# A change to a kernel

A Trainium2 kernel in Tile. Each change is traced through the code before it is run; then its result is given, and at the end why.

## The inputs

From the reference program:

~~~python
kernel_name = 'mk_adaln_attn_ffn_d1_seqx_r4_f3e687'
~~~

The reference program's inputs, by name, type and shape:

~~~text
x: float32 [4, 512, 512]
fside_BxSxS_0: float32 [4, 512, 512]
cond_512: float32 [4, 128]
L0_cond_w: float32 [512]
L0_cond_u: float32 [512]
L0_attn_Wq: float32 [512, 2048]
L0_attn_Wk: float32 [512, 2048]
L0_attn_Wv: float32 [512, 2048]
L0_attn_Wo: float32 [2048, 512]
L0_attn_betas: float32 [1, 16, 1, 128]
L0_cond2_w: float32 [512]
L0_cond2_u: float32 [512]
L0_ffn_W1: float32 [2048, 512]
L0_ffn_W2: float32 [512, 2048]
L0_ffn_W3: float32 [2048, 512]
~~~

## The kernel

This version passes the check below.

~~~python
import math
from contextlib import ExitStack, nullcontext
import concourse.bass as bass
import concourse.tile as tile
from concourse import mybir
from concourse._compat import with_exitstack
F32 = mybir.dt.float32
FR = mybir.dt.float32r
AF = mybir.ActivationFunctionType
ALU = mybir.AluOpType
AX = mybir.AxisListType
PSUM = bass.MemoryType.PSUM
DRAM = bass.MemoryType.DRAM
P = 128
NB, T, C = 4, 512, 512
NC = C // P
H = 16
NG = H // 2
NS = T // P
HID = 2048
DQ = 32
NH = HID // P
EXP30 = math.exp(30.0)
BIG = 3e38
EXP_LN_SET = 6
NJ = 16
NI = P // NJ
HB = 8
LATER = 150
GH = 2
STEP = 2
@with_exitstack
def tile_block(
    ctx: ExitStack,
    tc: tile.TileContext,
    xT: bass.AP,
    xB: bass.AP,
    fT: bass.AP,
    condT: bass.AP,
    cw: bass.AP,
    betas: bass.AP,
    wqk: bass.AP,
    wv: bass.AP,
    wo: bass.AP,
    w13: bass.AP,
    w2: bass.AP,
    had: bass.AP,
    eyes: bass.AP,
    mask: bass.AP,
    outT: bass.AP,
):
    nc = tc.nc
    V, S, G = nc.vector, nc.scalar, nc.gpsimd
    class Queue:
        fixed, last = False, None
        def put(self, r):
            if self.fixed and self.last is not None:
                tc.add_manual_dep(
                    r.ins,
                    self.last.name,
                    mybir.DependencyInfo(mybir.DependencyClass.NoSync, mybir.DependencyReason.DATA),
                    reason="order of the products",
                )
            self.last = r.ins
            return r
        def matmul(self, *a, **k):
            return self.put(nc.tensor.matmul(*a, **k))
        def transpose(self, *a, **k):
            return self.put(nc.tensor.transpose(*a, **k))
    PE = Queue()
    scale = 1.0 / math.sqrt(P)
    def dma(out, in_):
        return nc.sync.dma_start(out=out, in_=in_)
    class later:
        def __init__(self, n):
            self.n = n
        def __enter__(self):
            self.p = tc.cur_priority
            tc.cur_priority = self.p + self.n
        def __exit__(self, *a):
            tc.cur_priority = self.p
    S.add_instruction(
        mybir.InstLoadActFuncSet(
            name=nc.get_next_instruction_name(), engine=S.engine, ins=[], outs=[], act_func_set_id=EXP_LN_SET
        )
    )
    const = ctx.enter_context(tc.tile_pool(name="const", bufs=1))
    dram = ctx.enter_context(tc.tile_pool(name="park", bufs=1, space=DRAM))
    park2 = dram.tile([NB, P, NC, 2, NS, P // 2], F32, name="park2")
    parka = dram.tile([NB, P, NC, T], F32, name="parka")
    parkx = dram.tile([NB, P, NC, T], F32, name="parkx")
    parky = dram.tile([NB, P, NC, T], F32, name="parky")
    parkw = dram.tile([NH, P, C // DQ, DQ], F32, name="parkw")
    parkh = dram.tile([C // DQ, P, NH, DQ], F32, name="parkh")
    parkb = dram.tile([2, H * P], F32, name="parkb")
    condt = const.tile([P, NB], F32, name="condt")
    dma(condt, condT)
    cws = const.tile([P, 4, NC], F32, name="cws")
    dma(cws, cw)
    eye = const.tile([P, 2, P], F32, name="eye")
    dma(eye, eyes)
    ident, perm = eye[:, 0, :], eye[:, 1, :]
    masks = const.tile([P, P], F32, name="masks")
    dma(masks, mask)
    mz0 = const.tile([P, P + 1], F32, name="mz0")
    V.memset(mz0[:, 0:P], 0.0)
    V.memset(mz0[:, P : P + 1], -1.0 / P)
    def sigmoid(out, in_):
        S.activation(out, in_, AF.Exp, scale=-1.0)
        V.tensor_scalar(out, out, 1.0, None, ALU.add)
        V.reciprocal(out, out)
    tf = const.tile([P, NB], F32, name="tf")
    cb = const.tile([P, NB], F32, name="cb")
    hb = const.tile([P, NB], F32, name="hb")
    dec = const.tile([P, 2, NB, NC], F32, name="dec")
    rest = const.tile([P, 2, NB, NC], F32, name="rest")
    with tc.tile_pool(name="ini", bufs=1) as ini, tc.tile_pool(
        name="inip", bufs=1, space=PSUM
    ) as inip:
        ones = ini.tile([P, P], F32, name="ones")
        V.memset(ones, 1.0)
        ps = inip.tile([P, NB], F32, name="ps_tf")
        PE.matmul(ps, ones, condt, start=True, stop=True)
        sigmoid(tf, ps)
        row = ini.tile([16, P], F32, name="row")
        dma(row, betas)
        sg = ini.tile([16, P], F32, name="sg")
        sigmoid(sg, row)
        ng = ini.tile([16, P], F32, name="ng")
        om = ini.tile([16, P], F32, name="om")
        V.tensor_scalar(ng, sg, -1.0, None, ALU.mult)
        V.tensor_scalar(om, sg, -1.0, 1.0, ALU.mult, ALU.add)
        dma(parkb[0].rearrange("(h v) -> h v", v=P), ng)
        dma(parkb[1].rearrange("(h v) -> h v", v=P), om)
        V.tensor_scalar(cb, tf, -0.2, -0.8, ALU.mult, ALU.add)
        V.tensor_scalar(hb, tf, 0.5, 0.5, ALU.mult, ALU.add)
        ew = ini.tile([P, 2, NC], F32, name="ew")
        S.activation(ew, cws[:, 0:2, :], AF.Exp)
        S.activation(ew, ew, AF.Exp, scale=-1.0)
        for i in range(2):
            for b in range(NB):
                V.tensor_scalar(dec[:, i, b, :], ew[:, i, :], hb[:, b : b + 1], None, ALU.mult)
        lo = ini.tile([P, 2, NB, NC], F32, name="lo")
        V.tensor_scalar(lo, dec, -1.0, 1.0, ALU.mult, ALU.add)
        V.scalar_tensor_tensor(rest, dec, 1.0, lo, ALU.add, ALU.mult)
    def split(hi, lo, src, eng_hi, eng_lo):
        if eng_hi is S:
            S.copy(hi, src)
        else:
            eng_hi.tensor_copy(hi, src)
        eng_lo.tensor_tensor(lo, src, hi.bitcast(F32), ALU.subtract)
    attn = ExitStack()
    apool = attn.enter_context(tc.tile_pool(name="acts", bufs=1))
    cpool = attn.enter_context(tc.tile_pool(name="cond", bufs=1))
    def wkv(pool, b, c, which, done):
        dcol = dec[:, which, b, c : c + 1]
        d_bc = dcol.to_broadcast([P, T])
        kt = pool.tile([P, T], F32, name="kt")
        dma(kt, fT[b, :, c, :])
        e = pool.tile([P, T], F32, name="e")
        S.activation(e, kt, AF.Exp)
        eu = pool.tile([P, T], F32, name="eu")
        mark = S.activation(eu, kt, AF.Exp, bias=cws[:, 2 + which, c : c + 1])
        V.tensor_scalar(e, e, EXP30, None, ALU.min)
        ev = pool.tile([P, T], F32, name="ev")
        G.tensor_tensor(ev, e, kt, ALU.mult)
        last = pool.tile([P, 2], F32, name="last")
        for n, x in enumerate((e, ev)):
            V.tensor_tensor_scan(x, d_bc, x, 0.0, ALU.mult, ALU.add)
            V.tensor_tensor(last[:, n : n + 1], x[:, T - 1 : T], dcol, ALU.mult)
            S.mul(x, x, rest[:, which, b, c : c + 1])
            V.tensor_tensor_scan(x[:, ::-1], d_bc, x[:, ::-1], last[:, n : n + 1], ALU.mult, ALU.add)
        if pool is cpool:
            V.tensor_scalar(eu, eu, EXP30, None, ALU.min)
            G.tensor_tensor(e, e, eu, ALU.add)
            G.tensor_tensor(eu, eu, kt, ALU.mult)
        else:
            V.scalar_tensor_tensor(e, eu, EXP30, e, ALU.min, ALU.add)
            V.scalar_tensor_tensor(eu, eu, EXP30, kt, ALU.min, ALU.mult)
        G.tensor_tensor(ev, ev, eu, ALU.add)
        done(ev, e, eu, kt)
        return mark.ins
    def ratio(num, den, y, b):
        S.activation(y, den, AF.Ln)
        S.activation(y, y, AF.Exp, scale=-1.0)
        G.tensor_tensor(den, den, y, ALU.mult)
        V.scalar_tensor_tensor(y, den, 2.0, y, ALU.subtract, ALU.mult)
        V.scalar_tensor_tensor(num, num, cb[:, b : b + 1], y, ALU.mult, ALU.mult)
    def cond1(pool, b, c, done):
        def fin(num, den, y, kt):
            xt = kt if pool is cpool else pool.tile([P, T], F32, name="xt")
            dma(xt, xT[b, :, c, :])
            S.activation(xt, xt, AF.Exp, scale=-1.0)
            G.tensor_scalar(xt, xt, 1.0, 1.0, ALU.add, ALU.mult)
            V.scalar_tensor_tensor(den, den, 1e-8, xt, ALU.max, ALU.mult)
            V.tensor_scalar(den, den, BIG, None, ALU.min)
            ratio(num, den, y, b)
            done(num)
        return wkv(pool, b, c, 0, fin)
    def cond2_pre(pool, b, c):
        def fin(num, den, y, kt):
            V.tensor_scalar(den, den, 1e-8, BIG, ALU.max, ALU.min)
            ratio(num, den, y, b)
            nv = num.rearrange("p (s half r) -> p s half r", s=NS, half=2)
            for half in range(2):
                dma(park2[b - b % 2 + half, :, c, b % 2], nv[:, :, half, :])
        return wkv(pool, b, c, 1, fin)
    def w2_products(pool, ps_pool, hads, q):
        raw = pool.tile([P, NH, DQ], F32, name="w2raw")
        dma(raw, w2[q])
        ps = ps_pool.tile([P, NH, DQ], F32, name="big")
        nc.tensor.matmul(ps, hads, raw, start=True, stop=True)
        a = pool.tile([P, NH, DQ], F32, name="w2out")
        S.mul(a, ps, 1.0 / math.sqrt(HID))
        dma(parkh[q], a)
    def w2_sums(q):
        a = cpool.tile([P, NH, DQ], F32, name="kt")
        dma(a, parkh[q])
        o = cpool.tile([P, NH, DQ], F32, name="ev")
        for st in range(4):
            s = 1 << st
            av = a.rearrange("p (n two s) d -> p n two (s d)", two=2, s=s)
            ov = o.rearrange("p (n two s) d -> p n two (s d)", two=2, s=s)
            G.tensor_tensor(ov[:, :, 0], av[:, :, 0], av[:, :, 1], ALU.add)
            G.tensor_tensor(ov[:, :, 1], av[:, :, 0], av[:, :, 1], ALU.subtract)
            a, o = o, a
        dma(parkw[:, :, q, :].rearrange("j p d -> p j d"), a)
    wp = attn.enter_context(tc.tile_pool(name="w", bufs=1))
    jp = attn.enter_context(tc.tile_pool(name="job", bufs=2))
    rp = attn.enter_context(tc.tile_pool(name="raw", bufs=1))
    pbig = attn.enter_context(tc.tile_pool(name="pbig", bufs=3, space=PSUM))
    psml = attn.enter_context(tc.tile_pool(name="psml", bufs=1, space=PSUM))
    def load_split(src, name, bufs):
        hi = wp.tile([P, 1024], FR, name=name + "hi", bufs=bufs)
        lo = wp.tile([P, 1024], FR, name=name + "lo", bufs=bufs)
        for i in range(4):
            cols = bass.ts(i, T // 2)
            raw = rp.tile([P, T // 2], F32, name="raw", bufs=4)
            dma(raw, src[:, cols])
            split(hi[:, cols], lo[:, cols], raw, V, G)
        return hi, lo
    def load_group(g):
        ws = {}
        def qk(i):
            w = load_split(wqk[2 * g + i].rearrange("p a c k -> p (a c k)"), "qk", 3)
            ws[f"qk{i}"] = [t.rearrange("p (a c k) -> p a c k", a=2, c=NC) for t in w]
        qk(0)
        w = load_split(wv[g].rearrange("p c k -> p (c k)"), "v", 1)
        ws["v"] = [t.rearrange("p (c k) -> p c k", c=NC) for t in w]
        qk(1)
        for i, n in enumerate(("nbe", "omb")):
            t = wp.tile([P, 2 * P], F32, name=n, bufs=2)
            dma(t, parkb[i : i + 1, 256 * g : 256 * g + 256].to_broadcast([P, 256]))
            ws[n] = t.rearrange("p (h v) -> p h v", h=2)
        return ws
    def three(ps, pairs, first=True, last=True):
        n = 3 * len(pairs)
        i = 0
        for (lh, ll), (rh, rl) in pairs:
            for l, r in ((lh, rh), (lh, rl), (ll, rh)):
                PE.matmul(ps, l, r, start=first and i == 0, stop=last and i == n - 1)
                i += 1
    def values(ws, ahi, alo, out):
        vt = jp.tile([P, NS, 2, P + 1], F32, name="vt")
        vs = jp.tile([P, NS, 2, P], F32, name="vs")
        out += [vt, vs]
        G.memset(vt[:, :, :, P : P + 1], -1.0)
        whi, wlo = ws["v"]
        for tp in range(NS // 2):
            ps = pbig.tile([P, 2, 2, P], F32, name="big")
            for i in range(2):
                tsl = bass.ts(2 * tp + i, P)
                for c in range(NC):
                    three(
                        ps[:, i].rearrange("p h v -> p (h v)"),
                        [((ahi[:, c, tsl], alo[:, c, tsl]), (whi[:, c, :], wlo[:, c, :]))],
                        first=c == 0,
                        last=c == NC - 1,
                    )
                    if (i, c) in ((0, 2), (1, 1)):
                        yield
            S.copy(vt[:, 2 * tp : 2 * tp + 2, :, 0:P], ps)
            G.tensor_tensor(
                vs[:, 2 * tp : 2 * tp + 2],
                vt[:, 2 * tp : 2 * tp + 2, :, 0:P],
                ws["omb"][:, None, :, :].to_broadcast([P, 2, 2, P]),
                ALU.mult,
            )
            yield
    def project(ws, i, which, ahi, alo, out):
        whi, wlo = ws[f"qk{i}"]
        ps = pbig.tile([P, T], F32, name="big")
        for c in range(NC):
            for n, (l, r) in enumerate(((whi, ahi), (whi, alo), (wlo, ahi))):
                k = 3 * c + n
                PE.matmul(ps, l[:, which, c, :], r[:, c, :], start=k == 0, stop=k == 3 * NC - 1)
                if k in (3, 7):
                    yield
        full = jp.tile([P, T], F32, name="qk"[which] + "T")
        S.copy(full, ps)
        part = slice(P, T) if which == 0 else slice(0, T - P)
        sg = jp.tile([P, T - P], F32, name="qk"[which] + "s", bufs=3)
        S.activation(sg, full[:, part], AF.Exp)
        V.tensor_scalar(sg, sg, 1.0, None, ALU.min)
        V.scalar_tensor_tensor(sg, full[:, part], 1.0, sg, ALU.add, ALU.max)
        out += [full, sg.rearrange("p (s t) -> p s t", t=P)]
        yield
    def attend(ws, i, vt, vs, kT, ks, qT, qs, ohi, olo):
        yield
        sc = psml.tile([P, NS, P], F32, name="sc")
        for s in range(NS):
            PE.matmul(sc[:, s, :], qT[:, bass.ts(s, P)], kT[:, bass.ts(s, P)], start=True, stop=True)
        pr = jp.tile([P, NS, P], F32, name="pr")
        V.tensor_tensor(pr, sc, masks[:, None, :].to_broadcast([P, NS, P]), ALU.add)
        mx = jp.tile([P, NS], F32, name="mx")
        V.reduce_max(mx, pr, axis=AX.X)
        V.tensor_scalar(mx, mx, -scale, None, ALU.mult)
        sm = jp.tile([P, NS], F32, name="sm")
        for s in range(NS):
            S.activation(
                pr[:, s, :], pr[:, s, :], AF.Exp, bias=mx[:, s : s + 1], scale=scale, accum_out=sm[:, s : s + 1]
            )
        V.reciprocal(sm, sm)
        V.tensor_tensor(pr, pr, sm[:, :, None].to_broadcast([P, NS, P]), ALU.mult)
        kn_ps = psml.tile([P, NS - 1, P], F32, name="tr")
        for s in range(NS - 1):
            PE.transpose(kn_ps[:, s, :], ks[:, s, :], ident)
        kn = jp.tile([P, NS - 1, P], F32, name="kn")
        S.copy(kn, kn_ps)
        yield
        mem = mz0
        ams = []
        for s in range(NS):
            if s > 0:
                n = 2 if s < NS - 1 else 1
                qk_ps = psml.tile([P, 2, P + 1], F32, name="qk")
                if n == 2:
                    PE.matmul(qk_ps[:, 1, :], ks[:, s, :], mem, start=True, stop=True)
                PE.matmul(qk_ps[:, 0, :], qs[:, s - 1, :], mem, start=True, stop=True)
                rd = jp.tile([P, 2], F32, name="rd")
                V.reciprocal(rd[:, 0:n], qk_ps[:, 0:n, P])
                if n == 2:
                    V.scalar_tensor_tensor(
                        vt[:, s, i, 0:P], qk_ps[:, 1, 0:P], rd[:, 1:2], vt[:, s, i, 0:P], ALU.mult, ALU.add
                    )
                am = jp.tile([P, P], F32, name="am", bufs=6)
                V.scalar_tensor_tensor(am, qk_ps[:, 0, 0:P], rd[:, 0:1], ws["nbe"][:, i, :], ALU.mult, ALU.mult)
                ams.append(am)
                yield
            if s < NS - 1:
                up = psml.tile([P, P + 1], F32, name="up")
                PE.matmul(up, kn[:, s, :], vt[:, s, i, :], start=True, stop=True)
                new = jp.tile([P, P + 1], F32, name="mem", bufs=3)
                V.tensor_tensor(new, up, mem, ALU.add)
                mem = new
                yield
            if s == 1:
                pt_ps = psml.tile([P, NS, P], F32, name="tr")
                for t in range(NS):
                    PE.matmul(pt_ps[:, t, :], pr[:, t, :], perm, is_transpose=True, start=True, stop=True)
                pt = jp.tile([P, NS, P], F32, name="pt", bufs=1)
                S.copy(pt, pt_ps)
        yield "out"
        at = psml.tile([P, NS, P], F32, name="at")
        for s in range(NS):
            PE.matmul(at[:, s, :], vs[:, s, i, :], pt[:, s, :], start=True, stop=s == 0)
            if s > 0:
                PE.matmul(at[:, s, :], ams[s - 1], perm, is_transpose=True, start=False, stop=True)
        av = at.rearrange("p s (j i) -> p j s i", j=NJ)
        S.copy(ohi, av)
        V.tensor_tensor(olo, av, ohi.bitcast(F32), ALU.subtract)
    def project_out(k, ohi, olo, lo=0, n=T):
        cols = slice(lo, lo + n)
        for c in range(NC):
            ps = pbig.tile([P, n], F32, name="big")
            for jq in range(4):
                raw = op.tile([P, 4, P], F32, name="wor", bufs=3)
                dma(raw, wo[c, jq])
                whi = op.tile([P, 4, P], FR, name="wohi", bufs=2)
                wlo = op.tile([P, 4, P], FR, name="wolo", bufs=2)
                split(whi, wlo, raw, V, V)
                for i in range(4):
                    j = 4 * jq + i
                    three(
                        ps,
                        [((whi[:, i, :], wlo[:, i, :]), (ohi[:, j, cols], olo[:, j, cols]))],
                        first=j == 0,
                        last=j == NJ - 1,
                    )
                    if n == T or i % 2:
                        yield
            for m in range(lo, lo + n, T // 2):
                part = slice(m, m + T // 2)
                xc = rp.tile([P, T // 2], F32, name="raw", bufs=4)
                dma(xc, xB[k, :, c, part])
                V.tensor_tensor(xc, xc, ps[:, m - lo : m - lo + T // 2], ALU.add)
                dma(parkx[k, :, c, part], xc)
                sg = rp.tile([P, T // 2], F32, name="raw", bufs=4)
                S.activation(sg, xc, AF.Exp, scale=-1.0)
                S.activation(sg, sg, AF.Ln, bias=1.0)
                gate = S.activation(sg, sg, AF.Exp, scale=-1.0)
                b2 = rp.tile([P, T // 2], F32, name="raw", bufs=4)
                dma(b2, park2[k, :, c].rearrange("p b s r -> p (b s r)")[:, part])
                V.tensor_tensor(b2, b2, sg, ALU.mult)
                sent = dma(parky[k, :, c, part], b2)
        return gate.ins, sent.ins
    def act_tiles():
        return (
            apool.tile([P, NC, T], FR, name="hi", bufs=2),
            apool.tile([P, NC, T], FR, name="lo", bufs=2),
        )
    acts = {}
    ws = load_group(0)
    with tc.tile_pool(name="start1", bufs=1) as s1, tc.tile_pool(name="start0", bufs=3) as s0, tc.tile_pool(
        name="startw", bufs=4
    ) as sw:
        for b in range(2):
            hi, lo = acts[b] = act_tiles()
            for c in range(NC):
                pool = (cpool, s1)[c % 2] if b else s0
                with tc.issue_after(mark) if b else nullcontext():
                    m = cond1(pool, b, c, lambda a: split(hi[:, c, :], lo[:, c, :], a, S, V))
                mark = mark if b else m
        with later(LATER):
            hads = sw.tile([P, P], F32, name="hads", bufs=1)
            dma(hads, had)
            for q in range(C // DQ):
                w2_products(sw, pbig, hads, q)
    op = attn.enter_context(tc.tile_pool(name="wo", bufs=1, reuse_waits="tile"))
    opool = attn.enter_context(tc.tile_pool(name="heads", bufs=1, reuse_waits="tile"))
    conds = [lambda b=b, c=c: cond2_pre(cpool, b, c) for b in range(2) for c in range(NC)]
    conds += [
        lambda b=b, c=c: cond1(cpool, b, c, lambda a: dma(parka[b, :, c, :], a)) for b in range(2, NB) for c in range(NC)
    ]
    conds += [lambda b=b, c=c: cond2_pre(cpool, b, c) for b in range(2, NB) for c in range(NC)]
    pend = []
    for q in range(C // DQ):
        pend += conds[:1] + [lambda q=q: w2_sums(q)] + conds[1:2]
        conds = conds[2:]
    chains = []
    def advance(stop=None):
        for ch in list(chains):
            ch["wait"] -= 1
            if ch["wait"] > 0 or (ch["part"][0] == stop and ch["at"] == "out"):
                continue
            try:
                ch["at"] = next(ch["gen"])
                ch["wait"] = STEP
            except StopIteration:
                chains.remove(ch)
    def run(gen, stop=None):
        for _ in gen:
            advance(stop)
    def flat(t):
        return t.rearrange("p j b s h i -> p j (b s h i)")
    waiting = None
    PE.fixed = True
    for pair in range(2):
        for half in range(2):
            k = 2 * pair + half
            ohi = opool.tile([P, NJ, 2, NS, HB, NI], FR, name="ohi")
            olo = opool.tile([P, NJ, 2, NS, HB, NI], FR, name="olo")
            for gg in range(HB // 2):
                g = half * HB // 2 + gg
                for n in range(2):
                    ahi, alo = acts[2 * pair + n]
                    if n == 1 and (pair, g) != (1, NG - 1):
                        nxt = load_group((g + 1) % NG)
                    v = []
                    run(values(ws, ahi, alo, v))
                    for i in range(2):
                        qk = []
                        run(project(ws, i, 1, ahi, alo, qk))
                        run(project(ws, i, 0, ahi, alo, qk))
                        o = (slice(None), slice(None), n, slice(None), 2 * gg + i, slice(None))
                        chains.append(dict(gen=attend(ws, i, *v, *qk, ohi[o], olo[o]), wait=STEP, at=None, part=(k, n)))
                        if pend:
                            with later(LATER):
                                pend.pop(0)()
                    if waiting:
                        while any(ch["part"][0] < k for ch in chains):
                            advance(k)
                        run(project_out(*waiting), k)
                        waiting = None
                    if pair == 0 and g == NG - 1:
                        hi, lo = acts[2 + n] = act_tiles()
                        for c in range(NC):
                            for cols in (slice(0, T // 2), slice(T // 2, T)):
                                a = rp.tile([P, T // 2], F32, name="raw", bufs=4)
                                dma(a, parka[2 + n, :, c, cols])
                                split(hi[:, c, cols], lo[:, c, cols], a, V, G)
                ws = nxt
            waiting = (k, flat(ohi), flat(olo))
    while any(ch["part"] == (3, 0) for ch in chains):
        advance()
    run(project_out(*waiting, 0, T // 2))
    while chains:
        advance()
    before = tc.cur_priority
    rest_of = project_out(*waiting, T // 2, T // 2)
    while True:
        try:
            next(rest_of)
        except StopIteration as e:
            gate, sent = e.value
            break
    PE.fixed = False
    attn.close()
    fp = ctx.enter_context(tc.tile_pool(name="ffn", bufs=2, reuse_waits="tile"))
    wf = ctx.enter_context(tc.tile_pool(name="wf", bufs=1, reuse_waits="tile"))
    xf = {
        n: ctx.enter_context(tc.tile_pool(name=n, bufs=1, reuse_waits="tile"))
        for n in ("a0", "a1", "y0", "a2", "a3", "y1", "y2", "y3")
    }
    po = ctx.enter_context(tc.tile_pool(name="po", bufs=4, space=PSUM, reuse_waits="tile"))
    pg = ctx.enter_context(tc.tile_pool(name="pg", bufs=2, space=PSUM, reuse_waits="tile"))
    pl = ctx.enter_context(tc.tile_pool(name="pl", bufs=2, space=PSUM, reuse_waits="tile"))
    x1, acts = {}, {}
    def block(b):
        hi = xf[f"a{b}"].tile([P, NC, T], FR, name="hi")
        lo = xf[f"a{b}"].tile([P, NC, T], FR, name="lo")
        x1[b] = xf[f"y{b}"].tile([P, NC, T], F32, name="y")
        for c in range(NC):
            b2 = fp.tile([P, T], F32, name="b2")
            dma(b2, parky[b, :, c, :])
            split(hi[:, c, :], lo[:, c, :], b2, V, G)
        acts[b] = (hi, lo)
    def ffn_weights(hc):
        raw = wf.tile([P, 2, NC, P], F32, name="raw13", bufs=2)
        dma(raw, w13[hc])
        h13 = wf.tile([P, 2, NC, P], FR, name="w13hi", bufs=4)
        l13 = wf.tile([P, 2, NC, P], FR, name="w13lo", bufs=4)
        split(h13, l13, raw, V, G)
        raw = wf.tile([P, NC, P], F32, name="raw2", bufs=2)
        dma(raw.rearrange("p q d -> p (q d)"), parkw[hc].rearrange("p q d -> p (q d)"))
        h2 = wf.tile([P, NC, P], FR, name="w2hi", bufs=4)
        l2 = wf.tile([P, NC, P], FR, name="w2lo", bufs=4)
        split(h2, l2, raw, V, G)
        return (h13, l13), (h2, l2)
    after = tc.cur_priority
    tc.cur_priority = before
    block(0)
    nxt = [ffn_weights(hc) for hc in range(GH)]
    block(1)
    block(2)
    tc.cur_priority = max(after, tc.cur_priority)
    block(3)
    with tc.issue_after(sent):
        for b in range(NB):
            dma(x1[b], parkx[b])
    for g in range(NH // GH):
        w13s, w2s = zip(*nxt)
        if g < NH // GH - 1:
            nxt = [ffn_weights((g + 1) * GH + k) for k in range(GH)]
        for b in range(NB):
            ahi, alo = acts[b]
            hid = []
            for k in range(GH):
                whi, wlo = w13s[k]
                gp = pg.tile([P, T], F32, name="gp")
                three(gp, [((whi[:, 0, c, :], wlo[:, 0, c, :]), (ahi[:, c, :], alo[:, c, :])) for c in range(NC)])
                lp = pl.tile([P, T], F32, name="lp")
                three(lp, [((whi[:, 1, c, :], wlo[:, 1, c, :]), (ahi[:, c, :], alo[:, c, :])) for c in range(NC)])
                gs = fp.tile([P, T], F32, name="gs")
                with tc.issue_after(gate) if g == 0 else nullcontext():
                    S.activation(gs, gp, AF.Silu)
                V.tensor_tensor(gs, gs, lp, ALU.mult)
                hi = fp.tile([P, T], FR, name="hhi", bufs=4)
                lo = fp.tile([P, T], FR, name="hlo", bufs=4)
                split(hi, lo, gs, S, G)
                hid.append((hi, lo))
            for c in range(NC):
                op = po.tile([P, T], F32, name="op")
                three(op, [((w2s[k][0][:, c, :], w2s[k][1][:, c, :]), hid[k]) for k in range(GH)])
                V.tensor_tensor(x1[b][:, c, :], x1[b][:, c, :], op, ALU.add)
                if g == NH // GH - 1:
                    dma(outT[b, :, c, :], x1[b][:, c, :])
def kernel(**inputs):
    import numpy as np
    import concourse.bacc as bacc
    from concourse.bass_utils import run_bass_kernel_spmd
    a = {k: np.asarray(v) for k, v in inputs.items()}
    def chan(x):
        return x.transpose(0, 2, 1).reshape(NB, NC, P, T).transpose(0, 2, 1, 3)
    def blocked(x):
        x = x.reshape(2, 2, P, NC, NS, 2, P // 2)
        return x.transpose(0, 5, 2, 3, 1, 4, 6).reshape(NB, P, NC, T)
    def unblocked(y):
        y = y.reshape(2, 2, P, NC, 2, NS, P // 2)
        return y.transpose(0, 4, 2, 3, 5, 1, 6).reshape(NB, P, NC, T)
    def per_head(w):
        return w.reshape(NC, P, H, P).transpose(2, 1, 0, 3)
    def rows(w):
        return w.reshape(NH, P, NC, P).transpose(0, 3, 2, 1)
    hh = np.array([[1.0]], np.float32)
    for _ in range(7):
        hh = np.block([[hh, hh], [hh, -hh]])
    eye = np.eye(P, dtype=np.float32)
    tri = np.where(np.tril(np.ones((P, P), bool)), 0.0, -1e30).astype(np.float32)
    cols = [a[n].reshape(NC, P).T for n in ("L0_cond_w", "L0_cond2_w", "L0_cond_u", "L0_cond2_u")]
    arrays = {
        "xT": chan(a["x"]),
        "xB": blocked(chan(a["x"])),
        "fT": chan(a["fside_BxSxS_0"]),
        "condT": a["cond_512"].T,
        "cw": np.stack(cols, axis=1),
        "betas": a["L0_attn_betas"].reshape(H, P),
        "wqk": np.stack([per_head(a["L0_attn_Wq"]), per_head(a["L0_attn_Wk"])], axis=2),
        "wv": a["L0_attn_Wv"].reshape(NC, P, NG, 2 * P).transpose(2, 1, 0, 3),
        "wo": a["L0_attn_Wo"].reshape(4, 4, P, NC, P).transpose(3, 0, 2, 1, 4),
        "w13": np.stack([rows(a["L0_ffn_W1"]), rows(a["L0_ffn_W3"])], axis=2),
        "w2": a["L0_ffn_W2"].reshape(C // DQ, DQ, NH, P).transpose(0, 3, 2, 1),
        "had": hh,
        "eyes": np.stack([eye, eye[:, np.arange(P).reshape(NI, NJ).T.reshape(-1)]], axis=1),
        "mask": tri,
    }
    arrays = {k: np.ascontiguousarray(v) for k, v in arrays.items()}
    nc = bacc.Bacc("TRN2", target_bir_lowering=False, num_devices=1)
    args = {
        k: nc.dram_tensor(k, v.shape, mybir.dt.from_np(v.dtype), kind="ExternalInput").ap() for k, v in arrays.items()
    }
    args["outT"] = nc.dram_tensor("outT", (NB, P, NC, T), F32, kind="ExternalOutput").ap()
    with tile.TileContext(nc, schedule_with_timeline_sim=True) as tc:
        tile_block(tc, **args)
    r = run_bass_kernel_spmd(nc, [arrays], core_ids=[0])
    got = unblocked(np.asarray(r.results[0]["outT"]))
    return np.ascontiguousarray(got.transpose(0, 3, 2, 1).reshape(NB, T, C))
~~~

## The check

Each version is built for the chip and then run in the instruction-level simulator with its race detector on. The run must end, and the outputs must be finite and agree with the reference within bounds. A version can fail by a data race, a semaphore race, a deadlock, NaN or inf, wrong values, a read of memory that it has not written, or a refusal by the build. The simulator fills memory that was never written with NaN and refuses most reads of bytes that still belong to an earlier tile. Tile gives a tile its slot at its first write; tiles of one tag take their slots in the order in which the code first writes them, while other ready work may be reordered; a deadlock over slots is found when the kernel is built.

## Change 1, to the kernel above

~~~diff
--- before.py
+++ after.py
@@ -98,10 +98,8 @@
     cws = const.tile([P, 4, NC], F32, name="cws")
     dma(cws, cw)
     eye = const.tile([P, 2, P], F32, name="eye")
-    dma(eye, eyes)
     ident, perm = eye[:, 0, :], eye[:, 1, :]
     masks = const.tile([P, P], F32, name="masks")
-    dma(masks, mask)
     mz0 = const.tile([P, P + 1], F32, name="mz0")
     V.memset(mz0[:, 0:P], 0.0)
     V.memset(mz0[:, P : P + 1], -1.0 / P)
@@ -122,16 +120,6 @@
         ps = inip.tile([P, NB], F32, name="ps_tf")
         PE.matmul(ps, ones, condt, start=True, stop=True)
         sigmoid(tf, ps)
-        row = ini.tile([16, P], F32, name="row")
-        dma(row, betas)
-        sg = ini.tile([16, P], F32, name="sg")
-        sigmoid(sg, row)
-        ng = ini.tile([16, P], F32, name="ng")
-        om = ini.tile([16, P], F32, name="om")
-        V.tensor_scalar(ng, sg, -1.0, None, ALU.mult)
-        V.tensor_scalar(om, sg, -1.0, 1.0, ALU.mult, ALU.add)
-        dma(parkb[0].rearrange("(h v) -> h v", v=P), ng)
-        dma(parkb[1].rearrange("(h v) -> h v", v=P), om)
         V.tensor_scalar(cb, tf, -0.2, -0.8, ALU.mult, ALU.add)
         V.tensor_scalar(hb, tf, 0.5, 0.5, ALU.mult, ALU.add)
         ew = ini.tile([P, 2, NC], F32, name="ew")
@@ -151,7 +139,7 @@
         eng_lo.tensor_tensor(lo, src, hi.bitcast(F32), ALU.subtract)
     attn = ExitStack()
     apool = attn.enter_context(tc.tile_pool(name="acts", bufs=1))
-    cpool = attn.enter_context(tc.tile_pool(name="cond", bufs=1))
+    cpool = None
     def wkv(pool, b, c, which, done):
         dcol = dec[:, which, b, c : c + 1]
         d_bc = dcol.to_broadcast([P, T])
@@ -160,7 +148,7 @@
         e = pool.tile([P, T], F32, name="e")
         S.activation(e, kt, AF.Exp)
         eu = pool.tile([P, T], F32, name="eu")
-        mark = S.activation(eu, kt, AF.Exp, bias=cws[:, 2 + which, c : c + 1])
+        S.activation(eu, kt, AF.Exp, bias=cws[:, 2 + which, c : c + 1])
         V.tensor_scalar(e, e, EXP30, None, ALU.min)
         ev = pool.tile([P, T], F32, name="ev")
         G.tensor_tensor(ev, e, kt, ALU.mult)
@@ -171,12 +159,12 @@
             S.mul(x, x, rest[:, which, b, c : c + 1])
             V.tensor_tensor_scan(x[:, ::-1], d_bc, x[:, ::-1], last[:, n : n + 1], ALU.mult, ALU.add)
         if pool is cpool:
-            V.tensor_scalar(eu, eu, EXP30, None, ALU.min)
+            mark = V.tensor_scalar(eu, eu, EXP30, None, ALU.min)
             G.tensor_tensor(e, e, eu, ALU.add)
             G.tensor_tensor(eu, eu, kt, ALU.mult)
         else:
             V.scalar_tensor_tensor(e, eu, EXP30, e, ALU.min, ALU.add)
-            V.scalar_tensor_tensor(eu, eu, EXP30, kt, ALU.min, ALU.mult)
+            mark = V.scalar_tensor_tensor(eu, eu, EXP30, kt, ALU.min, ALU.mult)
         G.tensor_tensor(ev, ev, eu, ALU.add)
         done(ev, e, eu, kt)
         return mark.ins
@@ -228,26 +216,26 @@
     wp = attn.enter_context(tc.tile_pool(name="w", bufs=1))
     jp = attn.enter_context(tc.tile_pool(name="job", bufs=2))
     rp = attn.enter_context(tc.tile_pool(name="raw", bufs=1))
-    pbig = attn.enter_context(tc.tile_pool(name="pbig", bufs=3, space=PSUM))
-    psml = attn.enter_context(tc.tile_pool(name="psml", bufs=1, space=PSUM))
-    def load_split(src, name, bufs):
-        hi = wp.tile([P, 1024], FR, name=name + "hi", bufs=bufs)
-        lo = wp.tile([P, 1024], FR, name=name + "lo", bufs=bufs)
+    def load_split(src, name, pool, bufs, eng):
+        hi = pool.tile([P, 1024], FR, name=name + "hi", bufs=bufs)
+        lo = pool.tile([P, 1024], FR, name=name + "lo", bufs=bufs)
         for i in range(4):
             cols = bass.ts(i, T // 2)
             raw = rp.tile([P, T // 2], F32, name="raw", bufs=4)
             dma(raw, src[:, cols])
-            split(hi[:, cols], lo[:, cols], raw, V, G)
+            split(hi[:, cols], lo[:, cols], raw, eng, G)
         return hi, lo
-    def load_group(g):
+    def load_group(g, eng=V, extra=None):
         ws = {}
-        def qk(i):
-            w = load_split(wqk[2 * g + i].rearrange("p a c k -> p (a c k)"), "qk", 3)
+        def more(bufs):
+            return (extra, 1) if extra else (wp, bufs)
+        def qk(i, pool, bufs):
+            w = load_split(wqk[2 * g + i].rearrange("p a c k -> p (a c k)"), "qk", pool, bufs, eng)
             ws[f"qk{i}"] = [t.rearrange("p (a c k) -> p a c k", a=2, c=NC) for t in w]
-        qk(0)
-        w = load_split(wv[g].rearrange("p c k -> p (c k)"), "v", 1)
+        qk(0, wp, 3)
+        w = load_split(wv[g].rearrange("p c k -> p (c k)"), "v", *more(1), eng)
         ws["v"] = [t.rearrange("p (c k) -> p c k", c=NC) for t in w]
-        qk(1)
+        qk(1, *more(3))
         for i, n in enumerate(("nbe", "omb")):
             t = wp.tile([P, 2 * P], F32, name=n, bufs=2)
             dma(t, parkb[i : i + 1, 256 * g : 256 * g + 256].to_broadcast([P, 256]))
@@ -260,11 +248,58 @@
             for l, r in ((lh, rh), (lh, rl), (ll, rh)):
                 PE.matmul(ps, l, r, start=first and i == 0, stop=last and i == n - 1)
                 i += 1
-    def values(ws, ahi, alo, out):
+    def value_tiles(out):
         vt = jp.tile([P, NS, 2, P + 1], F32, name="vt")
         vs = jp.tile([P, NS, 2, P], F32, name="vs")
         out += [vt, vs]
         G.memset(vt[:, :, :, P : P + 1], -1.0)
+        return vt, vs
+    def keep_values(ws, tp, ps, vt, vs):
+        S.copy(vt[:, 2 * tp : 2 * tp + 2, :, 0:P], ps)
+        G.tensor_tensor(
+            vs[:, 2 * tp : 2 * tp + 2],
+            vt[:, 2 * tp : 2 * tp + 2, :, 0:P],
+            ws["omb"][:, None, :, :].to_broadcast([P, 2, 2, P]),
+            ALU.mult,
+        )
+    def keep_projection(which, ps, out):
+        full = jp.tile([P, T], F32, name="qk"[which] + "T")
+        S.copy(full, ps)
+        part = slice(P, T) if which == 0 else slice(0, T - P)
+        sg = jp.tile([P, T - P], F32, name="qk"[which] + "s", bufs=3)
+        S.activation(sg, full[:, part], AF.Exp)
+        V.tensor_scalar(sg, sg, 1.0, None, ALU.min)
+        V.scalar_tensor_tensor(sg, full[:, part], 1.0, sg, ALU.add, ALU.max)
+        out += [full, sg.rearrange("p (s t) -> p s t", t=P)]
+    def first_job(pool, ws, ahi, alo, v, qk):
+        vp = [pool.tile([P, 2, 2, P], F32, name=f"v{tp}") for tp in range(NS // 2)]
+        qp = [[pool.tile([P, T], F32, name=f"qk{i}{which}") for which in range(2)] for i in range(2)]
+        for c in range(NC):
+            for tp in range(NS // 2):
+                for i in range(2):
+                    tsl = bass.ts(2 * tp + i, P)
+                    three(
+                        vp[tp][:, i].rearrange("p h v -> p (h v)"),
+                        [((ahi[:, c, tsl], alo[:, c, tsl]), [w[:, c, :] for w in ws["v"]])],
+                        first=c == i == 0,
+                        last=c == NC - 1 and i == 1,
+                    )
+            for i in range(2):
+                for which in (1, 0):
+                    three(
+                        qp[i][which],
+                        [([w[:, which, c, :] for w in ws[f"qk{i}"]], (ahi[:, c, :], alo[:, c, :]))],
+                        first=c == 0,
+                        last=c == NC - 1,
+                    )
+        vt, vs = value_tiles(v)
+        for i in range(2):
+            for which in (1, 0):
+                keep_projection(which, qp[i][which], qk[i])
+        for tp in range(NS // 2):
+            keep_values(ws, tp, vp[tp], vt, vs)
+    def values(ws, ahi, alo, out):
+        vt, vs = value_tiles(out)
         whi, wlo = ws["v"]
         for tp in range(NS // 2):
             ps = pbig.tile([P, 2, 2, P], F32, name="big")
@@ -279,13 +314,7 @@
                     )
                     if (i, c) in ((0, 2), (1, 1)):
                         yield
-            S.copy(vt[:, 2 * tp : 2 * tp + 2, :, 0:P], ps)
-            G.tensor_tensor(
-                vs[:, 2 * tp : 2 * tp + 2],
-                vt[:, 2 * tp : 2 * tp + 2, :, 0:P],
-                ws["omb"][:, None, :, :].to_broadcast([P, 2, 2, P]),
-                ALU.mult,
-            )
+            keep_values(ws, tp, ps, vt, vs)
             yield
     def project(ws, i, which, ahi, alo, out):
         whi, wlo = ws[f"qk{i}"]
@@ -296,14 +325,7 @@
                 PE.matmul(ps, l[:, which, c, :], r[:, c, :], start=k == 0, stop=k == 3 * NC - 1)
                 if k in (3, 7):
                     yield
-        full = jp.tile([P, T], F32, name="qk"[which] + "T")
-        S.copy(full, ps)
-        part = slice(P, T) if which == 0 else slice(0, T - P)
-        sg = jp.tile([P, T - P], F32, name="qk"[which] + "s", bufs=3)
-        S.activation(sg, full[:, part], AF.Exp)
-        V.tensor_scalar(sg, sg, 1.0, None, ALU.min)
-        V.scalar_tensor_tensor(sg, full[:, part], 1.0, sg, ALU.add, ALU.max)
-        out += [full, sg.rearrange("p (s t) -> p s t", t=P)]
+        keep_projection(which, ps, out)
         yield
     def attend(ws, i, vt, vs, kT, ks, qT, qs, ohi, olo):
         yield
@@ -410,23 +432,47 @@
             apool.tile([P, NC, T], FR, name="lo", bufs=2),
         )
     acts = {}
-    ws = load_group(0)
-    with tc.tile_pool(name="start1", bufs=1) as s1, tc.tile_pool(name="start0", bufs=3) as s0, tc.tile_pool(
-        name="startw", bufs=4
-    ) as sw:
+    with (
+        tc.tile_pool(name="startx", bufs=1) as sx,
+        tc.tile_pool(name="start0", bufs=4) as s0,
+        tc.tile_pool(name="startw", bufs=3) as sw,
+        tc.tile_pool(name="w2p", bufs=2, space=PSUM) as w2p,
+        tc.tile_pool(name="first", bufs=1, space=PSUM) as fps,
+    ):
+        def betas_and_masks():
+            dma(eye, eyes)
+            dma(masks, mask)
+            row = sw.tile([16, P], F32, name="row", bufs=1)
+            dma(row, betas)
+            sg = sw.tile([16, P], F32, name="sg", bufs=1)
+            sigmoid(sg, row)
+            ng = sw.tile([16, P], F32, name="ng", bufs=1)
+            om = sw.tile([16, P], F32, name="om", bufs=1)
+            V.tensor_scalar(ng, sg, -1.0, None, ALU.mult)
+            V.tensor_scalar(om, sg, -1.0, 1.0, ALU.mult, ALU.add)
+            dma(parkb[0].rearrange("(h v) -> h v", v=P), ng)
+            dma(parkb[1].rearrange("(h v) -> h v", v=P), om)
         for b in range(2):
             hi, lo = acts[b] = act_tiles()
             for c in range(NC):
-                pool = (cpool, s1)[c % 2] if b else s0
                 with tc.issue_after(mark) if b else nullcontext():
-                    m = cond1(pool, b, c, lambda a: split(hi[:, c, :], lo[:, c, :], a, S, V))
+                    m = cond1(s0, b, c, lambda a: split(hi[:, c, :], lo[:, c, :], a, S, V if b else G))
                 mark = mark if b else m
-        with later(LATER):
-            hads = sw.tile([P, P], F32, name="hads", bufs=1)
-            dma(hads, had)
-            for q in range(C // DQ):
-                w2_products(sw, pbig, hads, q)
+            if b == 0:
+                betas_and_masks()
+                weights = {0: load_group(0, S)}
+                v1, qk1 = [], [[], []]
+                first_job(fps, weights[0], hi, lo, v1, qk1)
+                with later(LATER):
+                    hads = sw.tile([P, P], F32, name="hads", bufs=1)
+                    dma(hads, had)
+                    for q in range(C // DQ):
+                        w2_products(sw, w2p, hads, q)
+                weights[1] = load_group(1, S, sx)
+    pbig = attn.enter_context(tc.tile_pool(name="pbig", bufs=3, space=PSUM, reuse_waits="tile"))
+    psml = attn.enter_context(tc.tile_pool(name="psml", bufs=1, space=PSUM, reuse_waits="tile"))
     op = attn.enter_context(tc.tile_pool(name="wo", bufs=1, reuse_waits="tile"))
+    cpool = attn.enter_context(tc.tile_pool(name="cond", bufs=1))
     opool = attn.enter_context(tc.tile_pool(name="heads", bufs=1, reuse_waits="tile"))
     conds = [lambda b=b, c=c: cond2_pre(cpool, b, c) for b in range(2) for c in range(NC)]
     conds += [
@@ -435,7 +481,7 @@
     conds += [lambda b=b, c=c: cond2_pre(cpool, b, c) for b in range(2, NB) for c in range(NC)]
     pend = []
     for q in range(C // DQ):
-        pend += conds[:1] + [lambda q=q: w2_sums(q)] + conds[1:2]
+        pend += conds[:2] + [lambda q=q: w2_sums(q)]
         conds = conds[2:]
     chains = []
     def advance(stop=None):
@@ -460,36 +506,42 @@
             k = 2 * pair + half
             ohi = opool.tile([P, NJ, 2, NS, HB, NI], FR, name="ohi")
             olo = opool.tile([P, NJ, 2, NS, HB, NI], FR, name="olo")
-            for gg in range(HB // 2):
+            jobs = [(gg, n) for gg in range(HB // 2) for n in range(2)]
+            if k == 0:
+                jobs[1:3] = jobs[2:0:-1]
+            for gg, n in jobs:
                 g = half * HB // 2 + gg
-                for n in range(2):
-                    ahi, alo = acts[2 * pair + n]
-                    if n == 1 and (pair, g) != (1, NG - 1):
-                        nxt = load_group((g + 1) % NG)
-                    v = []
+                ahi, alo = acts[2 * pair + n]
+                if n == 1 and (pair, g) != (1, NG - 1) and (g + 1) % NG not in weights:
+                    weights[(g + 1) % NG] = load_group((g + 1) % NG)
+                ws = weights[g] if n == 0 else weights.pop(g)
+                ready = k == gg == n == 0
+                v = v1 if ready else []
+                if not ready:
                     run(values(ws, ahi, alo, v))
-                    for i in range(2):
-                        qk = []
+                for i in range(2):
+                    qk = qk1[i] if ready else []
+                    if not ready:
                         run(project(ws, i, 1, ahi, alo, qk))
                         run(project(ws, i, 0, ahi, alo, qk))
-                        o = (slice(None), slice(None), n, slice(None), 2 * gg + i, slice(None))
-                        chains.append(dict(gen=attend(ws, i, *v, *qk, ohi[o], olo[o]), wait=STEP, at=None, part=(k, n)))
-                        if pend:
-                            with later(LATER):
-                                pend.pop(0)()
-                    if waiting:
-                        while any(ch["part"][0] < k for ch in chains):
-                            advance(k)
-                        run(project_out(*waiting), k)
-                        waiting = None
-                    if pair == 0 and g == NG - 1:
-                        hi, lo = acts[2 + n] = act_tiles()
-                        for c in range(NC):
-                            for cols in (slice(0, T // 2), slice(T // 2, T)):
-                                a = rp.tile([P, T // 2], F32, name="raw", bufs=4)
-                                dma(a, parka[2 + n, :, c, cols])
-                                split(hi[:, c, cols], lo[:, c, cols], a, V, G)
-                ws = nxt
+                    o = (slice(None), slice(None), n, slice(None), 2 * gg + i, slice(None))
+                    gen = attend(ws, i, *v, *qk, ohi[o], olo[o])
+                    chains.append(dict(gen=gen, wait=STEP + 6 * (ready and i), at=None, part=(k, n)))
+                    if pend and (k > 0 or gg > 1 or n > gg == 1):
+                        with later(LATER):
+                            pend.pop(0)()
+                if waiting:
+                    while any(ch["part"][0] < k for ch in chains):
+                        advance(k)
+                    run(project_out(*waiting), k)
+                    waiting = None
+                if pair == 0 and g == NG - 1:
+                    hi, lo = acts[2 + n] = act_tiles()
+                    for c in range(NC):
+                        for cols in (slice(0, T // 2), slice(T // 2, T)):
+                            a = rp.tile([P, T // 2], F32, name="raw", bufs=4)
+                            dma(a, parka[2 + n, :, c, cols])
+                            split(hi[:, c, cols], lo[:, c, cols], a, V, G)
             waiting = (k, flat(ohi), flat(olo))
     while any(ch["part"] == (3, 0) for ch in chains):
         advance()
~~~

### Trace

1. The diff, hunk by hunk.
 - `dma(eye, eyes)` and `dma(masks, mask)` leave the top. The betas block leaves `ini`. Both return in `betas_and_masks()`, using pool `sw`.
 - `cpool = None` at first; the real pool opens later, after `op`.
 - `mark` in `wkv` becomes a Vector instruction.
 - `pbig` and `psml` open later, with `reuse_waits="tile"`. `load_split` and `load_group` take a pool and an engine.
 - `value_tiles`, `keep_values` and `keep_projection` are factored out. `first_job` adds six PSUM tiles.
 - The start section gets pools `sx`, `s0` (4), `sw` (3), `w2p` (2 banks) and `first` (6 banks).
 - `pend` is reordered to two conds and then one `w2_sums`.
 - The main loop gets the `jobs` list, the `weights` dict, `ready`, an extra `wait`, and a condition on `pend.pop(0)()`.

2. Moved constants. `eye`, `masks` and `parkb` are written in `betas_and_masks()`. That call comes before `load_group(0, S)`, which reads `parkb`, and before any `attend`, which reads `ident`, `perm` and `masks`. Those orders close.

3. PSUM. `first` holds v0, v1, qk00, qk01, qk10 and qk11, each 2048 bytes: 6 banks. With `w2p` that is 8. Later `pbig` has 3 and `psml` has sc, tr, qk, up and at: 8 again, after the `with` ends. The count fits.

4. Written bits in `vp[tp]`: i=0 and i=1 occupy disjoint halves of one bank, with their sums open together. `first=c == i == 0` gives start only to the first product of i=0. The first product of i=1 finds its bits clear and overwrites; c=1..3 add. The Trainium skill's PSUM page allows exactly this, provided the start is issued first. Could i=1 overtake, since `PE.fixed` is still False? Both first products write one bank of one tile, where Tile keeps two TensorE instructions in queue order, and i=0 is earlier in code. No reversal is shown.

5. Engines. `split(..., S, V if b else G)` uses GpSimd on SBUF tiles only. `keep_values` copies out of PSUM on ScalarE, then GpSimd reads SBUF `vt`. Legal. `mark` is traced before all b=1 work and waits on none of it, so `issue_after(mark)` closes no cycle.

6. SBUF. During the start: sx 16 KiB; s0 4·5·2 = 40 KiB; sw 12 + 0.5 + 2 KiB. That is about 71 KiB, on top of about 122 KiB (acts 32, w 36, job 47, raw 4, const about 3). The later set keeps the old members (op 14, cond 8, heads 64), so its total does not grow.

7. `weights[1]` keeps its v and qk1 tiles in `sx`, whose `with` has ended when group 1 is computed. Who could overwrite them? By stack order `op` (14 KiB) and then `cpool` take the first 16 KiB; `opool` starts at about 22 KiB. Jobs for k=0 are (0,0),(1,0),(0,1),(1,1),(2,0)..., since `jobs[2:0:-1]` is [(1,0),(0,1)]. The last reader of `sx` is (1,1). `op` is first written in k=1. `cpool` is first written at the first pop, so the pop condition must be evaluated. How the builder treats reads after the pool's exit is in no printed line.

8. Pop condition: `k > 0 or gg > 1 or n > gg == 1`. The last term means n > gg and gg == 1, hence n ≥ 2. But n is 0 or 1, so the term is never true. Pops in k=0 occur only in (2,0),(2,1),(3,0),(3,1), two each: 8. This is after (1,1), so step 7's overlap with `cpool` does not arise in program order.

9. Slots with the new cadence. The first two chains have effective starts 0 and 6 (wait 2 and 8). The chains of (1,0) start at 12 and 18. A chain's calls fall every 2 advances, and call 10 issues the `at` products. `pt` (1 buffer): chain 1 writes at 18, chain 0 reads at 20, and the next use of `tr` is at 22, so PE passes. `am` (6): the seventh allocation, at 22, reuses chain 0's first, released at 20. `mem` (3): the allocation at 18 can take the slot of the one from 12, last used at 16. `ks` (3): the fourth write follows advance 14, and chain 0's last read is at 12. No cycle.

10. Weights. `load_group(2)` is called at (1,1). It needs group 0's v and qk slots, last read in job (0,1), already issued. At (0,1) key 1 is present, so nothing is loaded. Keys are popped at n=1. Closed.

11. Who fills the DRAM parks in time? `pend` is now c0, c1, w0, c2, c3, w1, c4, c5, w2, c6, c7, w3, ... with c7 at position 10. c0..c7 are `cond2_pre` for b=0,1; c7 is b=1, c=3. For `parka`: c11 sits at position 16 and c15 at position 22. After k=1, gg=3, n=0 the pops number 8+14 = 22, and after n=1 they number 24. Both reads are covered. The total of 40 items ends with k=2 (8+16+16).

12. `park2` is read by `project_out(0)`, run under `if waiting:` in k=1 right after the i loop of job (0,0). Pops by then: 8 from k=0 plus 2 = 10, positions 0..9, the last being c6. Is c7 executed before? Inside `run(project_out(*waiting), k)` only `advance` is called, and it pops nothing. So c7 comes later.

13. The bytes. c7 is the only writer of `park2[0, :, 3, 1]`, through `dma(park2[b - b % 2 + half, :, c, b % 2], ...)`. `project_out` with k=0, c=3, m=256 reads `park2[k, :, c].rearrange("p b s r -> p (b s r)")[:, part]`. One b spans 4·64 = 256 elements, so columns 256..511 are exactly b=1. They are read with no earlier writer in the program. Tile can only make c7's write wait for this read; it cannot put c7 first.

14. Would the old counts have covered it? Earlier, k=0 popped 16 times, so all eight cond2 jobs preceded the read. Had (1,1) popped twice, 12 items would have included c7. The dead term of step 8 therefore removes the needed writes on every schedule.

15. Consequence: `b2` receives unwritten DRAM, NaN in the simulator. It is multiplied by `sg` and stored in `parky[0, :, 3, 256:512]`, which feeds the FFN.

16. Ranking. Certain on every schedule: the read of never-written `park2` bytes in k=1. Only possible: the reads of `sx` after its exit (step 7), whose overlap no printed line turns into a fault. NaN in the outputs would be the same fault seen later. The forecast is a failure by reading unwritten memory.

Verdict before the run: it reads memory that it has not written, or goes out of bounds (chance of passing: 5 in 100).

### Result

The version produced NaN or inf.

~~~text
NonfiniteError: park2_61 has 32768 nan elements, 100%
~~~

## Trying a fix

Steps 8, 12 and 13 found this: `park2_61` is `park2`, and 32768 = 128 · 256 is one `b2` read, all of it c7's missing block. One further pop in k=0 supplies c7; job (1,1) at i=1 gives it after the last `sx` read.

~~~diff
--- before.py
+++ after.py
@@ -528,5 +528,5 @@
                     gen = attend(ws, i, *v, *qk, ohi[o], olo[o])
                     chains.append(dict(gen=gen, wait=STEP + 6 * (ready and i), at=None, part=(k, n)))
-                    if pend and (k > 0 or gg > 1 or n > gg == 1):
+                    if pend and (k > 0 or gg > 1 or n == gg == i == 1):
                         with later(LATER):
                             pend.pop(0)()
~~~

Pops before `project_out(0)` become 1 + 8 + 2 = 11, positions 0 to 10, and c7 is position 10. Later reads of `parka` and `park2` only gain a pop. The new first pop follows both `project` runs of group 1's second head, so `kt` of `cpool` is not written in code order before a read of the `sx` bytes under it. The margin is exactly zero items, and an untested fault after the NaN may still show. Chance of passing: 85 in 100.

The patched version passed the check.

The run confirms that c7's write now precedes the read and that no second fault trips the check; the patched version was not run on a chip. The patch cures the fault: one added pop, no wait beyond the one that the read of `park2` needs for c7's write, and the change otherwise kept. It leaves no spare item before `project_out(0)`. The care taken over `sx` is not proven necessary.

## Why change 1 failed

A park in DRAM holds data for a read only if the writer is traced before it. Tile takes its dependencies from the accesses as traced and cannot put a later writer before an earlier read. Before the change k=0 popped 16 items and c7 stood at position 11, so the list ran ahead of the read. A chip would be harmed too (not run): it would load whatever DRAM held into the gated input of the FFN.

The trace in hindsight. The forecast before the first run was right. Steps 8, 12 and 13 decided it, and they hold.

Step 4 (which half's first product issues first) and step 7 (reads of `sx` tiles after the exit of its pool) rested on scheduler and builder behaviour that is not printed. The patched version keeps both, so the check accepts them; that settles nothing about a chip. The slot and weight orders of steps 9 and 10 are likewise consistent with the pass.

Step 8's finding that the first pop follows job (1,1) no longer describes the patched version. Its first pop lies inside that job, but after both `project` runs of i=1, so in program order `cpool` is still first written after the last read of `sx`.

To carry over. When a change reorders a work list or gates its pops by a condition, evaluate the condition for every loop value, chained comparisons included. Then compare the pops made before each consumer with the list position of its last producer.
